# A change to a kernel

A Trainium2 kernel in raw Bass. Each change is traced through the code before it is run; then its result is given, and at the end why.

## The inputs

From the reference program:

~~~python
kernel_name = 'mk_decoder_postln_d1_seqx_r8_68d850'
~~~

The reference program's inputs, by name, type and shape:

~~~text
x: float32 [64, 64, 128]
ctx_768: float32 [64, 64, 96]
L0_attn_g1: float32 [128]
L0_attn_Wq: float32 [1024, 128]
L0_attn_Wkv: float32 [128, 128]
L0_attn_Wout: float32 [128, 1024]
L0_attn_g2: float32 [128]
L0_xattn_Wq: float32 [128, 1024]
L0_xattn_Wk: float32 [96, 1024]
L0_xattn_Wv: float32 [96, 1024]
L0_xattn_Wo: float32 [1024, 128]
L0_xattn_bo: float32 [128]
L0_ffn_Wr: float32 [8, 128]
L0_ffn_br: float32 [8]
L0_ffn_Wl1: float32 [8, 128, 512]
L0_ffn_bl1: float32 [8, 512]
L0_ffn_Wl2: float32 [8, 256, 128]
L0_ffn_bl2: float32 [8, 128]
L0_ffn_biases_N: float32 [8]
~~~

## The kernel

This version passes the check below. Parts that the changes do not touch are left out, as marked.

~~~python
from contextlib import ExitStack
import concourse.bass as bass
from concourse import mybir
F32 = mybir.dt.float32
F32R = mybir.dt.float32r
BF16 = mybir.dt.bfloat16
U32 = mybir.dt.uint32
ALU = mybir.AluOpType
ACT = mybir.ActivationFunctionType
AX = mybir.AxisListType
P = 128
D = 128
SEQ = 64
PB = P // SEQ
HEADS = 16
DH = 64
NBLK = HEADS * DH // P
HBLK = NBLK // 2
EPS = 1e-5
FUTURE = -32768.0
def later(t, n):
    return t >= n if isinstance(t, int) else True
def decoder(nc, x, ctxT, g1, wqT, wkvT, woutT, g2, xwq, xwk, xwvT, xwo, bo, wrT, br, wl1, bl1, wl2, bl2, bN, out, xbuf, zbuf):
    TOK = x.shape[0]
    T = TOK // P
# ... lines 26 to 32 left out
    W = NBLK * P
    HW = W // 2
# ... lines 35 to 41 left out
    ROW = D + 2
# ... lines 43 to 45 left out
    NVO = HEADS * D // HW
    HVO = HEADS // NVO
    ctx = ExitStack()
    with ctx:
        def sb(name, shape, dt=F32):
            return ctx.enter_context(nc.sbuf_tensor(name, shape, dt))
        def sem(name):
            return ctx.enter_context(nc.semaphore(name))
        bank = [ctx.enter_context(nc.psum_tensor(f"bank{i}", [P, 512], F32)) for i in range(8)]
        ident = sb("ident", [P, P])
        ident_b = sb("ident_b", [P, P], BF16)
        causal = sb("causal", [P, HEADS // 2, SEQ], BF16)
# ... lines 58 to 61 left out
        caps = sb("caps", [P, HEADS + 1])
        g1_sb = sb("g1_sb", [P, 1])
        g2_sb = sb("g2_sb", [P, D])
        bo_sb = sb("bo_sb", [P, D])
# ... lines 66 to 68 left out
        wq_hi, wq_lo = sb("wq_hi", [P, W], F32R), sb("wq_lo", [P, W], F32R)
        wkv_sb = sb("wkv_sb", [P, 2 * DH])
        arena = sb("arena", [P, 4 * W + DH])
        wout_sb = arena[:, 0:W].rearrange("p (a d) -> p a d", a=NBLK)
        qn = arena[:, W:2 * W]
        OT = arena[:, 2 * W:3 * W].rearrange("p (a q) -> p a q", a=NBLK)
        wide = arena[:, 3 * W:4 * W + DH]
        xwq_hi, xwk_hi = sb("xwq_hi", [P, W], F32R), sb("xwk_hi", [CD, W], F32R)
        xwq_lo, xwk_lo = sb("xwq_lo", [P, W], F32R), sb("xwk_lo", [CD, W], F32R)
        early = sb("early", [P, 2 * W])
        xwvT_sb = early[:, 0:NBLK * CD].rearrange("p (a c) -> p a c", a=NBLK)
        xwo_sb = early[:, W:2 * W].rearrange("p (a d) -> p a d", a=NBLK)
        sg = early[:, W:W + W // 2].rearrange("p (b h) -> p b h", b=2)
        vo_hi, vo_lo = sb("vo_hi", [CD, NVO, HW], F32R), sb("vo_lo", [CD, NVO, HW], F32R)
# ... lines 83 to 86 left out
        wl2_sb = sb("wl2_sb", [P, NE, NH, D])
        b2_sb = early[0:3, 0:W]
        b2_up = early[0:3, W:W + W // 2].bitcast(BF16)
        b2_part = sb("b2_part", [3, NE, D], BF16)
        part = sb("part", [3, 3])
        X = sb("X", [P, T, D])
# ... lines 93 to 96 left out
        xn = sb("xn", [P, 2, D])
        xs = sb("xs", [P, 2, D])
        yS = sb("yS", [P, D])
        yg = sb("yg", [P, D])
        vS = sb("vS", [P, 2, DH])
        xT = sb("xT", [P, 2, P])
        xT_hi, xT_lo = sb("xT_hi", [P, 2, P], F32R), sb("xT_lo", [P, 2, P], F32R)
        ssq = sb("ssq", [P, HEADS + 1])
        rq = sb("rq", [P, HEADS + 1])
# ... lines 106 to 111 stand in the diff
        PT = sb("PT", [P, W])
        L = sb("L", [P, HEADS])
        rL = sb("rL", [P, 2, HEADS])
        mx = sb("mx", [P, HEADS])
        st2 = sb("st2", [P, 6])
        mv2 = sb("mv2", [P, 2])
        ve2 = sb("ve2", [P, 1])
        rs2 = sb("rs2", [P, 1])
        r1 = sb("r1", [P, D])
        r2 = sb("r2", [P, D])
# ... lines 122 to 143 left out
        before = sb("before", [P, G + 1, NE], BF16)
# ... lines 145 to 169 left out
        pastB = PR[:, 0, 0:(J - J_A) * (NE - 1)].rearrange("p (j e) -> p j e", j=J - J_A)
        over = xn[:, :, :].rearrange("p a d -> p (a d)").rearrange("p (e t) -> p e t", e=NE)
        til_to = yS[:, 0:NE * NE].rearrange("p (a e) -> p a e", a=NE)
        xin = KBD[:, :, :, :, :].rearrange("p a b c d -> p (a b c d)")[:, 0:XB * ROW]\
            .rearrange("p (b d) -> p b d", b=XB)
        yb = PT[:, :].rearrange("p (b d) -> p b d", b=YB)
        gT = stage[:, :].rearrange("p (b h) -> p b h", b=2)
        VBD_z = VBD[:, :, :, :, :].rearrange("p a b c d -> p (a b c d)")
        z_pair = [v.rearrange("p (t k d) -> p t k d", t=2 * GT, k=K2) for v in (
            VBD_z[:, 0:2 * W], VBD_z[:, 2 * W:4 * W], PR[:, :, :].rearrange("p a w -> p (a w)"),
            QT[:, :, :, :].rearrange("p a b c -> p (a b c)"))]
# ... lines 181 to 192 left out
        for c in range(2):
            slices.append((wqT[:, c * HW:(c + 1) * HW], P, wq_hi[:, c * HW:(c + 1) * HW], wq_lo[:, c * HW:(c + 1) * HW]))
        for src, rows, hi, lo in ((xwq, P, xwq_hi, xwq_lo), (xwk, CD, xwk_hi, xwk_lo)):
            for c in range(2):
                cs = slice(c * HW, (c + 1) * HW)
                slices.append((src[:, cs], rows, hi[:, cs], lo[:, cs]))
        SELF_SPLITS, CROSS_SPLITS, ALL_SPLITS = 2, 6, len(slices)
        def staging(n):
# ... lines 201 to 207 stand in the diff
            "k", "kbd0", "kbd1", "kbd2", "kbd3", "u", "u0", "u1", "u2", "u3", "s", "max", "sub", "exp", "norm", "sum",
            "pT_ps", "pT", "y", "r", "rb", "z1", "zrstd", "x2")}
        f = {n: sem("f_" + n) for n in (
            "ids", "xg", "T_ps", "T", "sc_ps", "sc", "scored", "sh", "ex", "top", "picks", "picked", "before", "pos", "where",
            "slot_f", "slot", "pex", "gates", "gate", "b2", "sent0", "sent1", "tableA", "tableB")}
        hs = {n: sem("h_" + n) for n in (
            "x0", "x1", "x2", "x3", "w0", "w1", "w2", "w3", "T1", "xT", "L1", "b1_now", "silu", "gT",
            "L2", "y", "yb", "put0", "put1", "put2", "put3", "put4", "put5", "put6", "put7", "b1")}
        o = {n: sem("o_" + n) for n in (
            "z0", "z1", "z2", "z3", "z4", "z5", "z6", "z7", "sum", "stats", "mean", "var", "rstd", "nb", "yo", "out")}
# ... lines 218 to 274 left out
        def of_tile(fn, i, q, back):
            t = i - back
            if isinstance(t, int) and not 0 <= t < J:
# ... lines 278 to 282 left out
        def pool_copy(dst, src):
            one = ones[:, :]
            if len(src.shape) == 3:
                one = one.unsqueeze(2)
            return nc.gpsimd.tensor_tensor(dst, src, one.broadcast_to(list(src.shape)), ALU.mult)
# ... lines 288 to 290 left out
        def b_k(copy, eng, t, c):
# ... lines 292 to 294 left out
            for h in range(2):
                r = slice(h * DH, (h + 1) * DH)
                copy(KBD[r, :, :, 2 * c:2 * c + 2, r].rearrange("d p s a k -> d (p s) a k"),
                     bank[CHUNK_BANK[c]][r, :].rearrange("d (a s k) -> d s a k", a=2, k=SEQ))\
                    .then_inc(b[f"kbd{c}"], 1)
# ... lines 300 to 311 left out
        def stage_of(fn, i, p, back):
            t = i - back
            if isinstance(t, int) and not 0 <= t < T:
                return
            fn(t, (p - back) % 2)
        @block.sync
        def _(sp):
# ... lines 319 to 323 left out
            for n, (src, rows, _, _) in enumerate(slices):
# ... lines 325 to 327 left out
                if n == 1:
                    sp.dma_start(wout_sb[:, :, :], woutT).then_inc(w_out, 16)
# ... lines 330 to 332 left out
            sp.dma_start(xbuf.rearrange("(p a) d -> p a d", p=P),
                         blank[:, :].bitcast(F32).unsqueeze(1).broadcast_to([P, xbuf.shape[0] // P, ROW])).then_inc(w_ids, 16)
# ... lines 335 to 372 left out
        def _(pool):
# ... lines 374 to 376 left out
            nc.gpsimd.memset(ident[:, :], 1.0).then_inc(consts, 1)
            nc.gpsimd.memset(ones[:, :], 1.0)
            nc.gpsimd.memset(ident_b[:, :], 1.0)
            nc.gpsimd.memset(causal[:, :, :], 0.0).then_inc(consts, 1)
            nc.gpsimd.memset(mhalf[:, :], -0.5).then_inc(consts, 1)
            nc.gpsimd.memset(euler[:, :], 2.718281828459045).then_inc(consts, 1)
            nc.gpsimd.memset(caps[:, 0:HEADS], 16.0e12).then_inc(consts, 1)
            nc.gpsimd.memset(caps[:, HEADS:HEADS + 1], 1.0e12).then_inc(consts, 1)
# ... lines 385 to 396 left out
            pool.wait_ge(consts, 8 + PB)
# ... lines 398 to 405 left out
            nc.gpsimd.memset(blank[:, D:D + 1], NOWHERE).then_inc(consts, 1)
# ... lines 407 to 424 left out
            def norms(t, p):
                pool.wait_ge(a["ssq"], t + 1)
                if later(t, 1):
                    pool.wait_ge(a["cap"], t)
                nc.gpsimd.tensor_tensor(rq[:, :], ssq[:, :], mhalf[:, 0:HEADS + 1], ALU.pow).then_inc(a["pow"], 1)
            def weights(t, p):
                pool.wait_ge(a["sum"], 2 * t + 2)
                v = PR[:, p, :].rearrange("q (h k) -> q h k", k=SEQ)
                nc.gpsimd.tensor_tensor(v, v, rL[:, p, :].unsqueeze(2).broadcast_to([P, HEADS, SEQ]), ALU.mult)\
                  .then_inc(a["norm"], 1)
# ... lines 435 to 446 left out
            def body(i, p):
                if isinstance(i, int) and i == T - 1:
# ... lines 449 to 456 left out
            def b_weights(t, p):
                pool.wait_ge(b["sum"], 2 * t + 2)
                v = PR[:, p, :].rearrange("q (h k) -> q h k", k=SEQ)
                nc.gpsimd.tensor_tensor(v, v, rL[:, p, :].unsqueeze(2).broadcast_to([P, HEADS, SEQ]), ALU.mult)\
                  .then_inc(b["norm"], 1)
# ... lines 462 to 491 left out
            def route_ids(g):
# ... lines 493 to 496 left out
                nc.gpsimd.iota(xg[:, :, :, D:D + 1].bitcast(U32), pattern=[[1, K2], [K2, GT], [0, 1]],
# ... lines 498 to 511 left out
            def put(t, q):
                pool.wait_ge(hs["yb"], t + 1)
                at = bass.IndirectOffsetOnAxis(ap=xin[:, t % XB, D:D + 1].bitcast(U32), axis=0)
# ... lines 515 to 529 left out
        def _(act):
            def x_T(t, p):
                act.wait_ge(a["xT_ps"], t + 1)
                if later(t, 2):
                    act.wait_ge(a["q"], 2 * (t - 1))
                    act.wait_ge(a["xlo"], t - 1)
                nc.scalar.activation(xT[:, p, :], bank[0][:, 0:P], ACT.Copy, scale=g1_sb[:, 0:1]).then_inc(a["xT"], 1)
                act.wait_ge(a["xT"], t + 1)
                nc.scalar.activation(xT_hi[:, p, :], xT[:, p, :], ACT.Copy).then_inc(a["xhi"], 1)
            def vo_round(c):
# ... lines 540 to 574 stand in the diff
                    act.wait_ge(a["o"], 2 * t)
                v = PT[:, :].rearrange("k (s a q) -> k s a q", s=PB, a=NBLK)
                act.wait_ge(a["pT_ps"], 2 * t + c + 1)
                nc.scalar.activation(v[:, :, c * HBLK:(c + 1) * HBLK, :],
                                     bank[4 + c][:, :].rearrange("k (a s q) -> k s a q", a=HBLK, s=PB),
                                     ACT.Copy).then_inc(a["pT"], 1)
            def o_T(t, p, s):
                if later(t, 1):
# ... lines 583 to 595 stand in the diff
            act.wait_ge(w_in, 32)
            act.wait_ge(zeroed, 1)
            def body(i, p):
                if isinstance(i, int) and i == 0:
                    x_T(0, 0)
# ... lines 601 to 610 stand in the diff
                if isinstance(i, int) and i == 0:
                    for c in range(NVO):
                        vo_round(c)
            pipeline(act, body, A_FIRST, T - 1)
            def x_hi(t, p):
                act.wait_ge(b["xT_ps"], t - p + 2)
                if later(t, 2):
                    act.wait_ge(b["q"], 2 * (t - p))
                nc.scalar.activation(xT_hi[:, p, :], bank[x_bank(t)][:, p * P:(p + 1) * P], ACT.Copy)\
                  .then_inc(b["xhi"], 1)
            def c_hi(t, p):
# ... lines 622 to 624 left out
                nc.scalar.activation(cT_hi[:, p, :], cT[:, p, :], ACT.Copy).then_inc(b["chi"], 1)
# ... lines 626 to 630 left out
            def b_q(t, c):
# ... lines 632 to 634 left out
                nc.scalar.activation(QT[:, :, 2 * c:2 * c + 2, :],
                                     bank[CHUNK_BANK[c]][:, :].rearrange("d (a p q) -> d p a q", a=2, p=2),
                                     ACT.Copy).then_inc(b["qT"], 1)
            def b_exp(t, p, c):
                act.wait_ge(b["sub"], 2 * t + c + 1)
                v = PR[:, p, c * HW:(c + 1) * HW]
                nc.scalar.activation(v, v, ACT.Exp, scale=DH ** -0.5).then_inc(b["exp"], 1)
            def b_pT(t, p):
                if later(t, 1):
                    act.wait_ge(b["y"], t)
                for c in range(2):
                    act.wait_ge(b["pT_ps"], 2 * t + c + 1)
                    nc.scalar.activation(PT[:, c * HW:(c + 1) * HW], bank[4 + c][:, :], ACT.Copy)\
                      .then_inc(b["pT"], 1)
            def cross(i, p):
# ... lines 650 to 682 left out
                if isinstance(i, int) and i == 0:
# ... lines 684 to 693 left out
            def route_rows(g):
# ... lines 695 to 697 left out
                for k in range(K2):
                    nc.scalar.activation(xg[:, k, :, 0:D], X[:, g * GT:(g + 1) * GT, :], ACT.Copy).then_inc(f["xg"], 1)
            def route_T(g):
# ... lines 701 to 703 left out
                nc.scalar.activation(fT[:, :, :].rearrange("d a t -> d (a t)"), bank[T_bank(g)][:, :], ACT.Copy)\
                  .then_inc(f["T"], 1)
            def route_exp(g):
# ... lines 707 to 709 left out
                nc.scalar.activation(ex[:, :, :], sh[:, :, :], ACT.Exp).then_inc(f["ex"], 1)
# ... lines 711 to 713 left out
            act.wait_ge(b["zero"], 1)
            def x_copy(t, q):
# ... lines 716 to 718 left out
                nc.scalar.activation(xT[:, q % 2, :], bank[0][:, 0:P], ACT.Copy).then_inc(hs["xT"], 1)
# ... lines 720 to 728 left out
            def y_out(t, q):
# ... lines 730 to 732 left out
                nc.scalar.activation(yb[:, t % YB, :], bank[6 + q % 2][:, 0:D], ACT.Copy, scale=xin[:, t % XB, D + 1:ROW])\
# ... lines 734 to 745 left out
            for g in range(G):
                act.wait_ge(o["nb"], g + 1)
                for tt in range(GT):
                    m = nc.scalar.activation(X[:, g * GT + tt, :], bank[SUM_BANK[g]][:, tt * D:(tt + 1) * D], ACT.Identity,
                                             bias=fnb[:, g, tt:tt + 1], scale=frs[:, g, tt:tt + 1])
                m.then_inc(o["yo"], 1)
        @block.vector
# ... lines 753 to 761 stand in the diff
                V.tensor_copy(hi, staging(n)).then_inc(split, 1)
                dve.wait_ge(split, 2 * n + 1)
                V.tensor_tensor(lo, staging(n), hi.bitcast(F32), ALU.subtract).then_inc(split, 1)
            def vo_split(c):
                dve.wait_ge(b["vo_hi"], c + 1)
                V.tensor_tensor(vo_lo[:, c, :], bank[4 + c][0:CD, :], vo_hi[:, c, :].bitcast(F32), ALU.subtract)\
                 .then_inc(b["vo_lo"], 1)
# ... lines 769 to 774 left out
            def ln_b(t, p):
# ... lines 776 to 778 left out
                V.tensor_scalar(xn[:, p, :], X[:, bass.ds(t, 1), :].rearrange("q a d -> q (a d)"), mv[:, p, 0:1],
                                rs[:, p, :], ALU.subtract, ALU.mult).then_inc(a["xn"], 1)
            def x_lo(t, p):
                dve.wait_ge(a["xhi"], t + 1)
                V.tensor_tensor(xT_lo[:, p, :], xT[:, p, :], xT_hi[:, p, :].bitcast(F32), ALU.subtract)\
                  .then_inc(a["xlo"], 1)
            def sums(t, p):
                dve.wait_ge(a["sq"], 3 * (t + 1))
                if later(t, 1):
                    dve.wait_ge(a["pow"], t)
                V.tensor_reduce(ssq[:, :], wide[:, :].rearrange("q (h d) -> q h d", d=DH), AX.X, ALU.add)\
                 .then_inc(a["ssq"], 1)
            def normalise(t, p):
                dve.wait_ge(a["pow"], t + 1)
                if later(t, 1):
# ... lines 794 to 804 stand in the diff
                    hs = slice(c * HEADS // 2, (c + 1) * HEADS // 2)
                    V.tensor_tensor(qn[:, c * HW:(c + 1) * HW].rearrange("q (h d) -> q h d", d=DH),
# ... lines 807 to 812 stand in the diff
                    dve.wait_ge(a["o"], 2 * (t - 1))
                for s in range(PB):
                    for h in range(2):
                        v = V.tensor_copy(VBD[h * DH:(h + 1) * DH, p, s, 0, h * DH:(h + 1) * DH],
                                          vS[s * SEQ:(s + 1) * SEQ, p, :])
                v.then_inc(a["v"], 1)
            def softmax(t, p):
                dve.wait_ge(a["exp"], 2 * (t + 1))
                v = PR[:, p, :].rearrange("q (h k) -> q h k", k=SEQ)
                V.tensor_reduce(L[:, :], v, AX.X, ALU.add).then_inc(a["sum"], 1)
                dve.wait_ge(a["sum"], 2 * t + 1)
                V.reciprocal(rL[:, p, :], L[:, :]).then_inc(a["sum"], 1)
            def tail_a(t, p):
                dve.wait_ge(a["yS"], t + 1)
                V.bn_stats(st2[:, :], yS[:, :]).then_inc(a["y1"], 1)
# ... lines 828 to 831 left out
                V.scalar_tensor_tensor(out=yg[:, :], in0=yS[:, :], scalar=mv2[:, 0:1], in1=g2_sb[:, :],
                                       op0=ALU.subtract, op1=ALU.mult).then_inc(a["yn"], 1)
            def tail_b(t, p):
# ... lines 835 to 838 left out
                V.scalar_tensor_tensor(out=r1[:, :], in0=yg[:, :], scalar=rs2[:, :],
                                       in1=X[:, bass.ds(t, 1), :].rearrange("q a d -> q (a d)"),
                                       op0=ALU.mult, op1=ALU.add).then_inc(a["yr"], 1)
# ... lines 842 to 847 left out
            def tail_c(t, p):
                dve.wait_ge(a["zrstd"], t + 1)
                V.tensor_scalar(X[:, bass.ds(t, 1), :].rearrange("q a d -> q (a d)"), r1[:, :], mv3[:, 0:1],
                                rs3[:, :], ALU.subtract, ALU.mult).then_inc(a["x1"], 1)
# ... lines 852 to 857 left out
            def body(i, p):
                if isinstance(i, int) and i == 0:
                    x_lo(0, 0)
                if isinstance(i, int) and i == 3:
                    dve.wait_ge(x_rest, 16)
                    dve.wait_ge(w_out, 32)
                stage_of(ln_a, i, p, -1)
                stage_of(sums, i, p, 0)
                stage_of(tail_b, i, p, 4)
                stage_of(ln_b, i, p, -1)
                if isinstance(i, int) and 2 <= 2 * i + 1 < ALL_SPLITS:
# ... lines 869 to 876 stand in the diff
                    for c in range(NVO):
                        vo_split(c)
                if isinstance(i, int) and 2 * i + 2 < ALL_SPLITS:
                    split_slice(2 * i + 2)
            pipeline(dve, body, A_FIRST, T - 1)
            def x_lo2(t, p):
                dve.wait_ge(b["xhi"], t - p + 2)
# ... lines 884 to 893 left out
            def b_max(t, p, c):
                dve.wait_ge(b["s"], 2 * t + c + 1)
                v = bank[6][:, :].rearrange("q (h k) -> q h k", k=SEQ)
                V.tensor_reduce(mx[:, 0:HEADS // 2], v, AX.X, ALU.max).then_inc(b["max"], 1)
                dve.wait_ge(b["max"], 2 * t + c + 1)
                if later(t, 2):
                    dve.wait_ge(b["pT_ps"], 2 * (t - 1))
                V.tensor_tensor(PR[:, p, c * HW:(c + 1) * HW].rearrange("q (h k) -> q h k", k=SEQ), v,
                                mx[:, 0:HEADS // 2].unsqueeze(2).broadcast_to([P, HEADS // 2, SEQ]), ALU.subtract)\
                 .then_inc(b["sub"], 1)
            def b_sum(t, p):
                dve.wait_ge(b["exp"], 2 * (t + 1))
                V.tensor_reduce(L[:, :], PR[:, p, :].rearrange("q (h k) -> q h k", k=SEQ), AX.X, ALU.add)\
                 .then_inc(b["sum"], 1)
                dve.wait_ge(b["sum"], 2 * t + 1)
                V.reciprocal(rL[:, p, :], L[:, :]).then_inc(b["sum"], 1)
            def b_tail_a(t, p, bk=1):
                dve.wait_ge(b["y"], t + 1)
                V.tensor_tensor(r1[:, :], bank[bk][:, 0:D], X[:, bass.ds(t, 1), :].rearrange("q a d -> q (a d)"),
# ... lines 913 to 921 left out
            def b_tail_b(t, p):
                dve.wait_ge(b["zrstd"], t + 1)
                V.tensor_scalar(X[:, bass.ds(t, 1), :].rearrange("q a d -> q (a d)"), r2[:, :], mv3[:, 0:1],
                                rs3[:, :], ALU.subtract, ALU.mult).then_inc(b["x2"], 1)
            dve.wait_ge(w_cross, 16)
            def cross(i, p):
                if i == 1:
                    dve.wait_ge(a["pT_ps"], 2 * T)
                    dve.wait_ge(a["norm"], T)
# ... lines 931 to 974 left out
            V.tensor_scalar(before[:, 0, :], eoff[:, :], 1.0 / P, None, ALU.mult).then_inc(f["before"], 1)
            V.tensor_tensor(upto[:, :, :], iota8[:, :].unsqueeze(2).broadcast_to([P, NE, NE]),
                            iota8[:, :].unsqueeze(1).broadcast_to([P, NE, NE]), ALU.is_ge)
            def split_b2(n):
# ... lines 979 to 982 left out
                if n == 1:
                    dve.wait_ge(f["b2"], 1)
                    V.tensor_scalar(out_of, b2_up[:, :], part[:, 0:1], None, ALU.mult).then_inc(f["b2"], 1)
# ... lines 986 to 1000 left out
            def score_add(g):
# ... lines 1002 to 1005 left out
                V.tensor_tensor(sc[:, :, :], bank[score_bank(g)][:, 0:GT * NE].rearrange("p (a b) -> p a b", a=GT),
                                br_sb[:, :].unsqueeze(1).broadcast_to(shape), ALU.add).then_inc(f["sc"], 1)
# ... lines 1008 to 1044 left out
                V.tensor_tensor(before[:, g + 1, :], before[:, g, :], here[:, :], ALU.add).then_inc(f["before"], 1)
            def where_sum(g):
# ... lines 1047 to 1054 left out
                V.tensor_tensor(where[:, :, :, :], pick[:, :, :, :],
                                bank[place_bank(g)][:, GT * NE:2 * GT * NE].rearrange("p (a b) -> p a b", a=GT)
                                .unsqueeze(1).broadcast_to(shape), ALU.mult).then_inc(f["where"], 1)
# ... lines 1058 to 1082 left out
            def table_a_tiles():
                dve.wait_ge(f["tableA"], 1)
                V.tensor_tensor(over[:, :, :], n_tok[:, :].unsqueeze(2).broadcast_to([P, NE, T]),
                                steps_up[:, :].unsqueeze(1).broadcast_to([P, NE, T]), ALU.is_ge).then_inc(f["tableA"], 1)
# ... lines 1087 to 1091 left out
                V.tensor_tensor(til_to[:, :, :], n_rem[:, :].unsqueeze(1).broadcast_to([P, NE, NE]), upto[:, :, :],
                                ALU.mult).then_inc(f["tableA"], 1)
                dve.wait_ge(f["tableA"], 5)
                V.tensor_reduce(til_end[:, :], til_to[:, :, :], AX.X, ALU.add).then_inc(f["tableA"], 1)
            def table_a_done():
# ... lines 1097 to 1103 left out
                V.tensor_scalar(jump[:, :], n_rem[:, :], -float(P), float(CAP), ALU.mult, ALU.add).then_inc(f["tableA"], 1)
            def table_a_rows():
# ... lines 1106 to 1109 left out
                V.tensor_tensor(pastA[:, :, :], til_end[:, 0:NE - 1].unsqueeze(1).broadcast_to(shape),
                                tile_no[:, 0:n].unsqueeze(2).broadcast_to(shape), ALU.is_le).then_inc(f["tableA"], 1)
# ... lines 1112 to 1114 left out
                V.tensor_tensor(pastA[:, :, :], pastA[:, :, :], jump[:, 0:NE - 1].unsqueeze(1).broadcast_to(shape),
                                ALU.mult).then_inc(f["tableA"], 1)
# ... lines 1117 to 1120 left out
                V.scalar_tensor_tensor(out=row_f[:, tiles], in0=tile_no[:, 0:n], scalar=float(P), in1=row_f[:, tiles],
                                       op0=ALU.mult, op1=ALU.add).then_inc(f["tableA"], 1)
                dve.wait_ge(f["tableA"], 14)
                V.tensor_copy(row_tab[:, tiles], row_f[:, tiles]).then_inc(f["tableA"], 1)
            def table_b_tiles():
                dve.wait_ge(f["tableB"], 1)
                V.tensor_tensor(over[:, :, :], n_tok[:, :].unsqueeze(2).broadcast_to([P, NE, T]),
                                steps[:, :].unsqueeze(1).broadcast_to([P, NE, T]), ALU.is_gt).then_inc(f["tableB"], 1)
# ... lines 1129 to 1133 left out
            def table_b_ends():
                dve.wait_ge(f["tableB"], 4)
                V.tensor_tensor(til_to[:, :, :], n_rem[:, :].unsqueeze(1).broadcast_to([P, NE, NE]), upto[:, :, :],
                                ALU.mult).then_inc(f["tableB"], 1)
                dve.wait_ge(f["tableB"], 5)
                V.tensor_reduce(til_end[:, :], til_to[:, :, :], AX.X, ALU.add).then_inc(f["tableB"], 1)
            def table_b_jumps():
# ... lines 1141 to 1145 left out
                V.tensor_scalar(jump[:, :], jump[:, :], float(P), float(CAP), ALU.mult, ALU.add).then_inc(f["tableB"], 1)
            def table_b_rows():
# ... lines 1148 to 1151 left out
                V.tensor_tensor(pastB[:, :, :], til_end[:, 0:NE - 1].unsqueeze(1).broadcast_to(shape),
                                tile_no[:, 0:n].unsqueeze(2).broadcast_to(shape), ALU.is_le).then_inc(f["tableB"], 1)
            def table_b_sums():
# ... lines 1155 to 1160 left out
                V.tensor_tensor(pastB[:, :, :], pastB[:, :, :], jump[:, 0:NE - 1].unsqueeze(1).broadcast_to(shape),
                                ALU.mult).then_inc(f["tableB"], 1)
            def table_b_out():
                tiles = slice(J_A, J)
# ... lines 1165 to 1169 left out
                V.tensor_scalar(til_end[:, 0:1], n_done[:, 0:1], float(P), None, ALU.mult)
                V.scalar_tensor_tensor(out=row_f[:, tiles], in0=tile_no[:, 0:n], scalar=float(P), in1=row_f[:, tiles],
                                       op0=ALU.mult, op1=ALU.add).then_inc(f["tableB"], 1)
# ... lines 1173 to 1184 left out
            def gates(t, q):
# ... lines 1186 to 1189 left out
                for c in range(NH):
                    m = V.scalar_tensor_tensor(out=gT[:, q % 2, c * P:(c + 1) * P],
                                               in0=bank[2 + q % 2][:, (NH + c) * P:(NH + c + 1) * P],
                                               scalar=b1_now[:, q % 2, NH + c:NH + c + 1],
                                               in1=sg[:, q % 2, c * P:(c + 1) * P], op0=ALU.add, op1=ALU.mult)
# ... lines 1195 to 1226 left out
            def out_stats(g):
                dve.wait_ge(o["sum"], g + 1)
                for tt in range(GT):
                    m = V.bn_stats(fst[:, g, tt, :], bank[SUM_BANK[g]][:, tt * D:(tt + 1) * D])
# ... lines 1231 to 1237 left out
            def out_shift(g):
                dve.wait_ge(o["rstd"], g + 1)
                V.scalar_tensor_tensor(out=fnb[:, g, :], in0=fmv[:, g, :, 0], scalar=-1.0, in1=frs[:, g, :],
                                       op0=ALU.mult, op1=ALU.mult).then_inc(o["nb"], 1)
# ... lines 1242 to 1245 left out
            out_shift(G - 1)
        @block.tensor
        def _(pe):
            M = nc.tensor.matmul
            def three(out_, l_hi, l_lo, r_hi, r_lo):
                M(out_, l_hi, r_lo, start=True, stop=False)
                M(out_, l_lo, r_hi, start=False, stop=False)
# ... lines 1253 to 1304 stand in the diff
                    pe.wait_ge(a["qT"], 2 * T)
                else:
                    pe.wait_ge(a["qT"], 2 * (t + 1) + c + 1)
                for k in range(HBLK):
                    blk = c * HBLK + k
                    m = nc.tensor.transpose(bank[4 + c][:, k * P:(k + 1) * P], PR[:, p, blk * P:(blk + 1) * P],
                                            ident[:, :])
                m.then_inc(a["pT_ps"], 1)
# ... lines 1313 to 1333 stand in the diff
                pe.wait_ge(w_vo, 32)
                for c in range(NVO):
                    r = slice(c // 2 * DH, (c // 2 + 1) * DH)
                    for k in range(HVO):
                        blk = c % 2 * HVO + k
                        m = M(bank[4 + c][0:CD, k * D:(k + 1) * D], xwvT_sb[r, blk, :], xwo_sb[r, blk, :],
                              start=True, stop=True)
                    m.then_inc(b["vo"], 1)
            def body(i, p):
                if isinstance(i, int) and i == 0:
# ... lines 1344 to 1346 left out
                    pe.wait_ge(zeroed, 1)
                if isinstance(i, int) and i == 3:
                    pe.wait_ge(w_out, 32)
                stage_of(qkv, i, p, 0)
                if isinstance(i, int) and i == 0:
                    vo_product()
                if isinstance(i, int) and i == 1:
# ... lines 1354 to 1364 stand in the diff
            def bx_T(t, p):
                pe.wait_ge(b["xs"], t + 1)
                if p == 0 and later(t, 1):
                    pe.wait_ge(b["kbd3"], t)
                if isinstance(t, int) and t == 2:
                    pe.wait_ge(a["yS"], T)
                nc.tensor.transpose(bank[x_bank(t)][:, p * P:(p + 1) * P], xs[:, p, :], ident[:, :])\
                  .then_inc(b["xT_ps"], 1)
            def pair_product(t, c, hi, lo, r_hi, r_lo):
                for k in range(2):
                    s = slice((2 * c + k) * P, (2 * c + k + 1) * P)
# ... lines 1376 to 1383 left out
            def b_k(t, c):
                pe.wait_ge(b["clo"], t + 2)
                pe.wait_ge(b["qT"], 2 * t + c + 1)
                pair_product(t, c, xwk_hi, xwk_lo, cT_hi, cT_lo).then_inc(b["k"], 1)
            def b_uv(t, p, c):
                if p:
                    pe.wait_ge(b[f"u{c}"], t)
                else:
                    pe.wait_ge(b[f"kbd{c}"], t + 2)
                    if c == 3:
                        pe.wait_ge(b["xlo"], T if isinstance(t, int) and t + 2 >= T else t + 4)
                three(bank[CHUNK_BANK[c]][:, :], cT_hi[:, p, :], cT_lo[:, p, :], vo_hi[:, c, :], vo_lo[:, c, :])\
                    .then_inc(b["u"], 1)
            def b_s(t, p, c):
                pe.wait_ge(b["qT"], 2 * (t - p) + 2 * c + 2)
                for n in (2 * c, 2 * c + 1):
                    pe.wait_ge(b[f"kbd{n}"], t - p + 2)
                if later(t, 1) or c:
                    pe.wait_ge(b["sub"], 2 * t + c)
                for k in range(HBLK):
                    for s in range(PB):
                        m = M(bank[6][s * SEQ:(s + 1) * SEQ, k * P:(k + 1) * P],
                              QT[:, p, c * HBLK + k, s * SEQ:(s + 1) * SEQ], KBD[:, p, s, c * HBLK + k, :],
                              start=True, stop=True)
                m.then_inc(b["s"], 1)
            def b_pT(t, p):
                pe.wait_ge(b["norm"], t + 1)
                for c in range(2):
                    if later(t, 1):
                        pe.wait_ge(b["pT"], 2 * t)
                    for k in range(HBLK):
                        blk = c * HBLK + k
                        m = nc.tensor.transpose(bank[4 + c][:, k * P:(k + 1) * P], PR[:, p, blk * P:(blk + 1) * P],
                                                ident[:, :])
                    m.then_inc(b["pT_ps"], 1)
            def b_y(t, p, bk=1):
                pe.wait_ge(b["pT"], 2 * (t + 1))
# ... lines 1421 to 1424 left out
                for k in range(NBLK):
                    for s in range(PB):
                        m = M(bank[bk][s * SEQ:(s + 1) * SEQ, 0:D], PT[:, k * P + s * SEQ:k * P + (s + 1) * SEQ],
                              VBD[:, p, s, k, :], start=(k == 0), stop=(k == NBLK - 1))
                m.then_inc(b["y"], 1)
            def route_T(g):
# ... lines 1431 to 1433 left out
                for tt in range(GT):
                    m = nc.tensor.transpose(bank[T_bank(g)][:, tt * P:(tt + 1) * P], X[:, GT * g + tt, :], ident[:, :])
                m.then_inc(f["T_ps"], 1)
            def route_scores(g):
# ... lines 1438 to 1440 left out
                for tt in range(GT):
                    m = M(bank[score_bank(g)][:, tt * NE:(tt + 1) * NE], fT[:, tt, :], wr_sb[:, :], start=True, stop=True)
                m.then_inc(f["sc_ps"], 1)
            def route_places(g):
# ... lines 1445 to 1447 left out
                if g in (G_A - 1, G - 1):
                    pe.wait_ge(f["before"], g + 2)
                    M(bank[place_bank(g)][:, 2 * GT * NE:2 * GT * NE + NE], ones_b[:, :], before[:, g + 1, :],
                      start=True, stop=True)
                M(at, tri_b[:, :], picked[:, :, :], start=True, stop=False)
                for tt in range(GT - 1):
                    M(at[:, tt + 1:GT, :], ones_b[:, :], picked[:, tt:tt + 1, :].broadcast_to([P, GT - 1 - tt, NE]),
                      start=False, stop=False)
                M(at, ones_b[:, :], before[:, g, :].unsqueeze(1).broadcast_to([P, GT, NE]), start=False, stop=True)\
# ... lines 1457 to 1501 left out
            pe.wait_ge(a["kn"], T)
# ... lines 1503 to 1505 left out
            pe.wait_ge(a["oT"], 2 * (T - 1))
            pe.wait_ge(a["exp"], 2 * T)
            pe.wait_ge(split, 2 * CROSS_SPLITS)
            pe.wait_ge(b["zero"], 1)
            def x_T_slot(t, q):
# ... lines 1511 to 1513 left out
                if later(t, 1):
                    pe.wait_ge(hs["xT"], t)
                nc.tensor.transpose(bank[0][:, 0:P], xin[:, t % XB, 0:D], ident[:, :]).then_inc(hs["T1"], 1)
            def layer1(t, q):
                if t < 2:
                    pe.wait_ge(b[f"u{t + 1}"], T)
                pe.wait_ge(hs["xT"], t + 1)
# ... lines 1521 to 1523 left out
                for c in range(2 * NH):
                    m = M(bank[2 + q % 2][:, c * P:(c + 1) * P], w_now[:, q, c * P:(c + 1) * P], xT[:, q % 2, :],
                          start=True, stop=True)
                m.then_inc(hs["L1"], 1)
            def layer2(t, q):
# ... lines 1529 to 1532 left out
                for c in range(NH):
                    M(bank[6 + q % 2][:, 0:D], gT[:, q % 2, c * P:(c + 1) * P],
                          wl2_sb[:, bass.ds(e, 1), c, :].rearrange("h n d -> h (n d)"), start=(c == 0), stop=False)
                M(bank[6 + q % 2][:, 0:D], ones_b[0:3, :], b2_part[:, bass.ds(e, 1), :].rearrange("r n d -> r (n d)"),
# ... lines 1537 to 1553 left out
            def sum_free(g):
                n = SUM_BANK[g]
                if n == 0:
                    pe.wait_ge(hs["xT"], J)
                elif n == 1:
                    pe.wait_ge(f["where"], G)
                elif n in (2, 3):
                    pe.wait_ge(hs["gT"], J)
                elif n in (6, 7):
                    pe.wait_ge(hs["yb"], J)
            for g in range(G):
                sum_free(g)
                M(bank[SUM_BANK[g]][:, :], ident[:, :], X[:, g * GT:(g + 1) * GT, :].rearrange("q a d -> q (a d)"),
                  start=True, stop=False)
            for g in range(G):
                pe.wait_ge(o[f"z{g}"], 16)
                M(bank[SUM_BANK[g]][:, :], ident[:, :], z_group[g][:, :, 0, :], start=False, stop=False)
                M(bank[SUM_BANK[g]][:, :], ident[:, :], z_group[g][:, :, 1, :], start=False, stop=True).then_inc(o["sum"], 1)
def kernel(x, ctx_768, L0_attn_g1, L0_attn_Wq, L0_attn_Wkv, L0_attn_Wout, L0_attn_g2, L0_xattn_Wq, L0_xattn_Wk,
# ... lines 1573 to 1577 left out
    def lay(v, shape=None, order=None):
        v = np.asarray(v)
        if shape is not None:
            v = v.reshape(shape)
        if order is not None:
            v = v.transpose(order)
        return np.ascontiguousarray(v)
    B, S, width = x.shape
    NE, _, H2 = L0_ffn_Wl1.shape
    arrays = {
        "x": lay(x, (B * S, width)),
        "ctxT": lay(ctx_768, (B * S, -1), (1, 0)),
# ... lines 1590 to 1596 stand in the diff
        "xwvT": lay(L0_xattn_Wv, (-1, NBLK, P), (2, 1, 0)),
        "xwo": lay(L0_xattn_Wo, (NBLK, P, width), (1, 0, 2)),
        "bo": lay(L0_xattn_bo),
        "wrT": lay(L0_ffn_Wr, None, (1, 0)),
        "br": lay(L0_ffn_br),
        "wl1": lay(L0_ffn_Wl1, None, (1, 0, 2)),
        "bl1": lay(L0_ffn_bl1, (NE, H2 // P, P), (2, 0, 1)),
        "wl2": lay(L0_ffn_Wl2, (NE, H2 // 2 // P, P, width), (2, 0, 1, 3)),
        "bl2": lay(L0_ffn_bl2, (-1,)),
        "bN": lay(L0_ffn_biases_N),
# ... lines 1607 to 1609 left out
    out = nc.dram_tensor("out", (B * S, width), F32, kind="ExternalOutput").ap()
    rows = NE * B * S + 8 * P
    xbuf = nc.dram_tensor("xbuf", (rows, width + 2), F32, kind="Internal").ap()
    zbuf = nc.dram_tensor("zbuf", (2 * B * S, width), F32, kind="Internal").ap()
    decoder(nc, *args, out, xbuf, zbuf)
    r = run_bass_kernel_spmd(nc, [{f"in_{n}": v for n, v in arrays.items()}], core_ids=[0])
    return r.results[0]["out"].reshape(B, S, width)
~~~

## The check

Each version is built for the chip and then run in the instruction-level simulator with its race detector on. The run must end, and the outputs must be finite and agree with the reference within bounds. A version can fail by a data race, a semaphore race, a deadlock, NaN or inf, wrong values, a read of memory that it has not written, or a refusal by the build. The simulator fills memory that was never written with NaN and refuses most reads of bytes that still belong to an earlier tile. The race detector takes semaphore waits and drains, with what follows from them, as order. Queue order serves between TensorE's matmuls and transposes, except in the row-tile case below; on another engine it does not order a compute instruction's write after an earlier compute instruction's read, whatever the distance. It also counts as data races, when nothing orders them, two engines on one PSUM bank and 32-partition quadrant, reads included; two matmuls from different row tiles of one tiling mode into one bank and quadrant; and two Pool instructions in which different Q7 cores both read or both write the same 16 partitions, the cores being counted from each operand's start partition. A wait on an engine's compute instruction covers its earlier compute instructions. Most reads of SBUF or PSUM bytes last written under another tensor's name are refused, padding included.

## Change 1, to the kernel above

~~~diff
--- before.py
+++ after.py
@@ -106,6 +106,7 @@
         rinv = sb("rinv", [P, HEADS + 1])
         kn = sb("kn", [P, PB, DH])
         QT = sb("QT", [P, 2, NBLK, P])
+        kT = sb("kT", [P, 2, P])
         KBD = sb("KBD", [P, 2, PB, NBLK, P])
         VBD = sb("VBD", [P, 2, PB, NBLK, P])
         PR = sb("PR", [P, 2, W])
@@ -201,7 +202,7 @@
             return PT[:, n * HW:(n + 1) * HW] if n < SELF_SPLITS else stage[0:slices[n][1], :]
         a = {n: sem("a_" + n) for n in (
             "stats", "rstd", "xn", "xT_ps", "xT", "xhi", "xlo", "kv", "q", "sq", "vS", "v", "ssq", "pow",
-            "cap", "qn", "kn", "knT", "kbd", "qT_ps", "qT", "s", "exp", "sum", "norm", "pT_ps", "pT",
+            "cap", "qn", "kn", "knT", "kT", "qT_ps", "qT", "s", "exp", "sum", "norm", "pT_ps", "pT",
             "o", "oT", "y", "yS", "y1", "yrstd", "yn", "yr", "z1", "zrstd", "x1")}
         b = {n: sem("b_" + n) for n in (
             "vo", "vo_hi", "vo_lo", "zero", "ctx", "chi", "clo", "xs", "xT_ps", "xhi", "xlo", "q", "qT",
@@ -540,35 +541,31 @@
                 act.wait_ge(b["vo"], c + 1)
                 nc.scalar.activation(vo_hi[:, c, :], bank[4 + c][0:CD, :], ACT.Copy).then_inc(b["vo_hi"], 1)
             def squares(t, p):
-                act.wait_ge(a["kv"], t + 1)
                 if later(t, 1):
                     act.wait_ge(a["ssq"], t)
-                nc.scalar.activation(wide[:, W:W + DH], bank[1][:, 0:DH], ACT.Square).then_inc(a["sq"], 1)
-                if later(t, 2):
-                    act.wait_ge(a["v"], t - 1)
-                nc.scalar.activation(vS[:, p, :], bank[1][:, DH:2 * DH], ACT.Copy).then_inc(a["vS"], 1)
                 for c in range(2):
                     act.wait_ge(a["q"], 2 * t + c + 1)
                     nc.scalar.activation(wide[:, c * HW:(c + 1) * HW], bank[2 + c][:, :], ACT.Square)\
                       .then_inc(a["sq"], 1)
+                act.wait_ge(a["kv"], t + 1)
+                nc.scalar.activation(wide[:, W:W + DH], bank[1][:, 0:DH], ACT.Square).then_inc(a["sq"], 1)
+                if later(t, 2):
+                    act.wait_ge(a["v"], t - 1)
+                nc.scalar.activation(vS[:, p, :], bank[1][:, DH:2 * DH], ACT.Copy).then_inc(a["vS"], 1)
             def q_T(t, p):
-                act.wait_ge(a["knT"], t + 1)
                 if later(t, 2):
                     act.wait_ge(a["s"], 2 * (t - 1))
-                for h in range(2):
-                    r = slice(h * DH, (h + 1) * DH)
-                    k = nc.scalar.activation(KBD[r, p, :, 0, r], bank[7][r, 0:P].rearrange("d (s k) -> d s k", s=PB),
-                                             ACT.Copy)
-                k.then_inc(a["kbd"], 1)
                 for c in range(2):
                     act.wait_ge(a["qT_ps"], 2 * t + c + 1)
                     nc.scalar.activation(QT[:, p, c * HBLK:(c + 1) * HBLK, :].rearrange("d a q -> d (a q)"),
                                          bank[4 + c][:, :], ACT.Copy).then_inc(a["qT"], 1)
+                act.wait_ge(a["knT"], t + 1)
+                nc.scalar.activation(kT[:, p, :], bank[0][:, 2 * P:3 * P], ACT.Copy).then_inc(a["kT"], 1)
             def exp_half(t, p, c):
                 if later(t, 2):
                     act.wait_ge(a["pT_ps"], 2 * (t - 1))
                 act.wait_ge(a["s"], 2 * t + c + 1)
-                nc.scalar.activation(PR[:, p, c * HW:(c + 1) * HW], bank[6][:, :], ACT.Exp, scale=16.0)\
+                nc.scalar.activation(PR[:, p, c * HW:(c + 1) * HW], bank[6 + c][:, :], ACT.Exp, scale=16.0)\
                   .then_inc(a["exp"], 1)
             def p_T(t, p, c):
                 if later(t, 1):
@@ -583,13 +580,13 @@
                     act.wait_ge(a["y"], t)
                 act.wait_ge(a["o"], 2 * t + s + 1)
                 nc.scalar.activation(OT[:, :, s * SEQ:(s + 1) * SEQ],
-                                     bank[0 if s else 7][:, :].rearrange("d (a q) -> d a q", a=NBLK), ACT.Copy)\
+                                     bank[4 + s][:, :].rearrange("d (a q) -> d a q", a=NBLK), ACT.Copy)\
                   .then_inc(a["oT"], 1)
             def y_evac(t, p):
                 act.wait_ge(a["y"], t + 1)
                 if later(t, 1):
                     act.wait_ge(a["yn"], t)
-                nc.scalar.activation(yS[:, :], bank[0][:, 0:D], ACT.Copy).then_inc(a["yS"], 1)
+                nc.scalar.activation(yS[:, :], bank[0][:, P:2 * P], ACT.Copy).then_inc(a["yS"], 1)
             act.dma_start(xwvT_sb[:, :, :], xwvT).then_inc(w_vo, 16)
             act.dma_start(xwo_sb[:, :, :], xwo).then_inc(w_vo, 16)
             act.dma_start(cT[:, :, :], ctxT[:, 0:2 * P].rearrange("c (a t) -> c a t", a=2)).then_inc(b["ctx"], 16)
@@ -601,10 +598,10 @@
                 stage_of(squares, i, p, 0)
                 stage_of(q_T, i, p, 1)
                 stage_of(y_evac, i, p, 3)
-                stage_of(lambda t, q: exp_half(t, q, 0), i, p, 1)
                 stage_of(lambda t, q: p_T(t, q, 0), i, p, 2)
                 stage_of(lambda t, q: p_T(t, q, 1), i, p, 2)
                 stage_of(x_T, i, p, -1)
+                stage_of(lambda t, q: exp_half(t, q, 0), i, p, 1)
                 stage_of(lambda t, q: exp_half(t, q, 1), i, p, 1)
                 stage_of(lambda t, q: o_T(t, q, 0), i, p, 2)
                 stage_of(lambda t, q: o_T(t, q, 1), i, p, 2)
@@ -753,9 +750,8 @@
         def _(dve):
             V = nc.vector
             V.memset(seen[:, :], 0.0)
-            V.memset(KBD[:, :, :, 0, :], 0.0)
             V.memset(VBD[:, :, :, 0, :], 0.0).then_inc(zeroed, 1)
-            V.memset(KBD[:, :, :, 1:NBLK, :], 0.0).then_inc(b["zero"], 1)
+            V.memset(KBD[:, :, :, :, :], 0.0).then_inc(b["zero"], 1)
             def split_slice(n):
                 _, rows, hi, lo = slices[n]
                 dve.wait_ge(staged, 16 * max(n + 1, SELF_SPLITS))
@@ -794,11 +790,6 @@
                     dve.wait_ge(a["kn"], t)
                 V.tensor_tensor(rinv[:, :], rq[:, :], caps[:, :], ALU.min).then_inc(a["cap"], 1)
                 dve.wait_ge(a["cap"], t + 1)
-                dve.wait_ge(a["vS"], t + 1)
-                if later(t, 1):
-                    dve.wait_ge(a["knT"], t)
-                V.tensor_scalar(kn[:, :, :], bank[1][:, 0:DH].unsqueeze(1).broadcast_to([P, PB, DH]),
-                                rinv[:, HEADS:HEADS + 1], None, ALU.mult).then_inc(a["kn"], 1)
                 for c in range(2):
                     if later(t, 1):
                         dve.wait_ge(a["qT_ps"], 2 * t)
@@ -807,6 +798,11 @@
                                     bank[2 + c][:, :].rearrange("q (h d) -> q h d", d=DH),
                                     rinv[:, hs].unsqueeze(2).broadcast_to([P, HEADS // 2, DH]), ALU.mult)\
                      .then_inc(a["qn"], 1)
+                dve.wait_ge(a["vS"], t + 1)
+                if later(t, 1):
+                    dve.wait_ge(a["knT"], t)
+                V.tensor_scalar(kn[:, :, :], bank[1][:, 0:DH].unsqueeze(1).broadcast_to([P, PB, DH]),
+                                rinv[:, HEADS:HEADS + 1], None, ALU.mult).then_inc(a["kn"], 1)
             def v_bd(t, p):
                 dve.wait_ge(a["vS"], t + 1)
                 if later(t, 2):
@@ -869,8 +865,8 @@
                     split_slice(2 * i + 1)
                 stage_of(tail_a, i, p, 3)
                 stage_of(v_bd, i, p, 1)
+                stage_of(x_lo, i, p, -1)
                 stage_of(normalise, i, p, 0)
-                stage_of(x_lo, i, p, -1)
                 stage_of(softmax, i, p, 1)
                 stage_of(tail_c, i, p, 4)
                 if isinstance(i, int) and i == 0:
@@ -1253,52 +1249,52 @@
                 return M(out_, l_hi, r_hi, start=False, stop=True)
             def x_T(t, p):
                 pe.wait_ge(a["xn"], t + 1)
-                if later(t, 4):
-                    pe.wait_ge(a["yS"], t - 3)
-                elif t:
+                if later(t, 1):
                     pe.wait_ge(a["xT"], t)
                 nc.tensor.transpose(bank[0][:, 0:P], xn[:, p, :], ident[:, :]).then_inc(a["xT_ps"], 1)
             def qkv(t, p):
                 pe.wait_ge(a["xT"], t + 1)
-                if later(t, 1):
-                    pe.wait_ge(a["kn"], t)
-                M(bank[1][:, 0:2 * DH], xT[:, p, :], wkv_sb[:, :], start=True, stop=True).then_inc(a["kv"], 1)
                 pe.wait_ge(a["xlo"], t + 1)
-                if later(t, 1):
-                    pe.wait_ge(a["qn"], 2 * t)
                 for c in range(2):
+                    if later(t, 1):
+                        pe.wait_ge(a["qn"], 2 * (t - 1) + c + 1)
                     s = slice(c * HW, (c + 1) * HW)
                     three(bank[2 + c][:, :], xT_hi[:, p, :], xT_lo[:, p, :], wq_hi[:, s], wq_lo[:, s])\
                         .then_inc(a["q"], 1)
+                if later(t, 1):
+                    pe.wait_ge(a["kn"], t)
+                M(bank[1][:, 0:2 * DH], xT[:, p, :], wkv_sb[:, :], start=True, stop=True).then_inc(a["kv"], 1)
             def qk_T(t, p):
-                pe.wait_ge(a["kn"], t + 1)
-                if later(t, 2):
-                    pe.wait_ge(a["oT"], 2 * (t - 1))
-                elif t:
-                    pe.wait_ge(a["kbd"], t)
-                nc.tensor.transpose(bank[7][:, 0:P], kn[:, :, :].rearrange("q s d -> q (s d)"), ident[:, :])\
-                  .then_inc(a["knT"], 1)
                 for c in range(2):
                     pe.wait_ge(a["qn"], 2 * t + c + 1)
                     if later(t, 2):
-                        pe.wait_ge(a["pT"], 2 * (t - 2) + c + 1)
+                        pe.wait_ge(a["oT"], 2 * (t - 2) + c + 1)
                     for k in range(HBLK):
                         blk = c * HBLK + k
                         m = nc.tensor.transpose(bank[4 + c][:, k * P:(k + 1) * P], qn[:, blk * P:(blk + 1) * P],
                                                 ident[:, :])
                     m.then_inc(a["qT_ps"], 1)
-            def scores(t, p, c):
-                pe.wait_ge(a["kbd"], t + 1)
-                pe.wait_ge(a["qT"], 2 * t + c + 1)
-                if later(t, 1) or c:
-                    pe.wait_ge(a["exp"], 2 * t + c)
-                M(bank[6][:, :], ident_b[:, :], causal[:, :, :].rearrange("q h k -> q (h k)"), start=True, stop=False)
-                for k in range(HBLK):
-                    for s in range(PB):
-                        m = M(bank[6][s * SEQ:(s + 1) * SEQ, k * P:(k + 1) * P],
-                              QT[:, p, c * HBLK + k, s * SEQ:(s + 1) * SEQ], KBD[:, p, s, 0, :],
-                              start=False, stop=(k == HBLK - 1))
-                m.then_inc(a["s"], 1)
+                pe.wait_ge(a["kn"], t + 1)
+                if later(t, 1):
+                    pe.wait_ge(a["kT"], t)
+                nc.tensor.transpose(bank[0][:, 2 * P:3 * P], kn[:, :, :].rearrange("q s d -> q (s d)"), ident[:, :])\
+                  .then_inc(a["knT"], 1)
+            def scores(t, p):
+                pe.wait_ge(a["kT"], t + 1)
+                pe.wait_ge(a["qT"], 2 * t + 2)
+                if later(t, 1):
+                    pe.wait_ge(a["exp"], 2 * t)
+                for h in range(2):
+                    M(bank[6 + h][:, :], ident_b[:, :], causal[:, :, :].rearrange("q h k -> q (h k)"), start=True, stop=False)
+                for k in range(NBLK):
+                    for h in range(2):
+                        r = slice(h * DH, (h + 1) * DH)
+                        for s in range(PB):
+                            m = M(bank[6 + h][s * SEQ:(s + 1) * SEQ, k * SEQ:(k + 1) * SEQ],
+                                  QT[r, p, k, s * SEQ:(s + 1) * SEQ], kT[r, p, s * SEQ:(s + 1) * SEQ],
+                                  start=False, stop=(k == NBLK - 1))
+                        if k == NBLK - 1:
+                            m.then_inc(a["s"], 1)
             def p_T(t, p, c):
                 pe.wait_ge(a["norm"], t + 1)
                 if isinstance(t, int) and t + 1 >= T:
@@ -1313,21 +1309,14 @@
             def values(t, p, s):
                 pe.wait_ge(a["pT"], 2 * (t + 1))
                 pe.wait_ge(a["v"], t + 1)
-                if s and isinstance(t, int) and t >= T - 3:
-                    pe.wait_ge(a["xT"], T)
-                    pe.wait_ge(a["yS"], t)
-                elif s:
-                    pe.wait_ge(a["xT"], t + 4)
-                elif isinstance(t, int) and t == T - 1:
-                    pe.wait_ge(a["oT"], 2 * t)
-                else:
-                    pe.wait_ge(a["kbd"], t + 2)
-                M(bank[0 if s else 7][:, :], VBD[:, p, s, 0, :], PT[:, s * HW:(s + 1) * HW], start=True, stop=True)\
+                M(bank[4 + s][:, :], VBD[:, p, s, 0, :], PT[:, s * HW:(s + 1) * HW], start=True, stop=True)\
                     .then_inc(a["o"], 1)
             def project(t, p):
                 pe.wait_ge(a["oT"], 2 * (t + 1))
+                if later(t, 1):
+                    pe.wait_ge(a["yS"], t)
                 for k in range(NBLK):
-                    m = M(bank[0][:, 0:D], OT[:, k, :], wout_sb[:, k, :], start=(k == 0), stop=(k == NBLK - 1))
+                    m = M(bank[0][:, P:2 * P], OT[:, k, :], wout_sb[:, k, :], start=(k == 0), stop=(k == NBLK - 1))
                 m.then_inc(a["y"], 1)
             pe.wait_ge(consts, 11)
             def vo_product():
@@ -1354,11 +1343,10 @@
                     pe.wait_ge(b["vo_lo"], NVO)
                 stage_of(qk_T, i, p, 1)
                 stage_of(project, i, p, 3)
-                stage_of(lambda t, q: scores(t, q, 0), i, p, 1)
                 stage_of(lambda t, q: p_T(t, q, 0), i, p, 2)
                 stage_of(lambda t, q: p_T(t, q, 1), i, p, 2)
                 stage_of(x_T, i, p, -1)
-                stage_of(lambda t, q: scores(t, q, 1), i, p, 1)
+                stage_of(scores, i, p, 1)
                 stage_of(lambda t, q: values(t, q, 0), i, p, 2)
                 stage_of(lambda t, q: values(t, q, 1), i, p, 2)
             pipeline(pe, body, A_FIRST, T - 1)
@@ -1590,7 +1578,7 @@
         "g1": lay(L0_attn_g1),
         "wqT": lay(L0_attn_Wq, None, (1, 0)),
         "wkvT": lay(L0_attn_Wkv, None, (1, 0)),
-        "woutT": lay(L0_attn_Wout, (width, NBLK, P), (2, 1, 0)),
+        "woutT": lay(L0_attn_Wout, (width, NBLK // 2, 2, 2, DH), (2, 4, 3, 1, 0)).reshape(P, NBLK, width),
         "g2": lay(L0_attn_g2),
         "xwq": lay(L0_xattn_Wq),
         "xwk": lay(L0_xattn_Wk),
~~~

### Trace

1. The diff in order:
- New SBUF `kT` [P, 2, P], 1 KiB per partition.
- Semaphore "kbd" in `a` is replaced by "kT".
- ACT `squares`: the q squares now precede the kv square and the `vS` copy.
- ACT `q_T`: the copies into `KBD` go. `QT` is written first, then `kT` from `bank[0][:, 2P:3P]`.
- ACT `exp_half` reads `bank[6 + c]`, `o_T` reads `bank[4 + s]`, and `y_evac` reads `bank[0][:, P:2P]`.
- ACT body: `exp_half` 0 moves behind `x_T`.
- DVE: one memset over all of `KBD`; `kn` after `qn`; `x_lo` before `normalise`.
- PE `x_T`: the yS wait goes. `qkv`: q precedes kv.
- PE `qk_T`: `knT` comes last, into bank 0. `scores` uses 64-row tiles into banks 6 and 7. `values` uses banks 4 and 5 and loses its waits. `project` uses bank 0 columns P:2P and waits yS >= t.
- PE body: a single `scores` stage after `x_T`.
- Host: `woutT` is permuted.

2. Head order. `scores` puts block k, half h, at columns `k * SEQ` of bank 6+h, so PR column h*512 + k*64 holds head 2k+h. A 128-wide block c*4+kk, half j, then holds head 4kk+2j+c. The host reshape gives axes (w, kk, j, c, d), and the order (2, 4, 3, 1, 0) gives row j*64+d and block c*4+kk. The same head comes out. Sums in `L` and `rL` follow PR's own order, so the values agree.

3. Is the score operand right? `kn` holds two copies of k, so its transpose has k over d in rows 0:64 and again in 64:128. `QT[r, p, k, ...]` against `kT[r, p, ...]` contracts 64 rows that both start at h*64. The output is 64 partitions at s*64. Both operands share start partitions, which is legal.

4. Do two row tiles meet in one bank? Row tile h writes only bank 6+h, and the two s tiles use different quadrants. The causal product is a full-array instruction with `start=True`, and it sets the bits of all 512 columns before the adds. `vo_product` used rows 64:128 in bank 6, but at i = 1 PE waits `b["vo_lo"]` for NVO before any `scores`. No clash.

5. Score release. `scores(t)` waits exp >= 2t, so both halves of t-1 have been read. The s increments come from the last matmul of h=0 and then of h=1. `exp_half` c waits 2t+c+1 and reads bank 6+c, which is finished by then. ACT reading bank 6 beside PE in bank 7 is two different banks.

6. Banks 4 and 5. `qk_T(t)` waits oT >= 2(t-2)+c+1, covering `o_T(t-2)`, the last reader. `p_T(i-2)` waits qT up to `2 * (t + 1) + c + 1`, which is the copy of tile i-1. `values(t)` waits pT >= 2(t+1), so the PT copies have left the banks. These hold.

7. `kT` slots. `q_T(t)` waits s >= 2(t-1), so `scores(t-2)` is done with slot t%2 before the write. `scores(t)` waits kT >= t+1. Closed by those two waits.

8. kv and q. `qkv` waits qn >= 2(t-1)+c+1. The ACT square of the same bank precedes that through sq, ssq, pow and cap. For bank 1, `kn` waits vS >= t+1, and `qkv` waits kn >= t. Both are ordered.

9. Bank 0 now serves three uses: x^T in 0:P, y in P:2P, k^T in 2P:3P. Disjoint columns do not help: the Trainium skill's PSUM page says a collision goes by bank and 32-partition quadrant, and each of these accesses covers all four quadrants. Every PE write must therefore be ordered with every ACT read of the bank. PE in iteration i runs `qkv(i)`, `qk_T(i-1)`, `project(i-3)`, `p_T(i-2)`, `x_T(i+1)`, `scores(i-1)`, `values(i-2)`. ACT runs `squares(i)`, `q_T(i-1)`, `y_evac(i-3)`, `p_T(i-2)`, `x_T(i+1)`, exps, `o_T(i-2)`.

10. Is the `knT` write of tile i-1 safe? `qkv(i)` waited xT >= i+1, the ACT `x_T(i)` of iteration i-1. That covers the earlier `kT(i-2)` and `y_evac(i-4)` on ACT. This write is ordered.

11. Is `project(i-3)`, directly behind it, ordered with ACT's `kT(i-1)` copy? Take i = 3. PE transposes `kn` of tile 2 into bank 0 and raises knT to 3. ACT waits `a["knT"], t + 1` = 3 and reads `bank[0][:, 2 * P:3 * P]`. PE goes on to `project(0)`: it waits oT >= 2, which is `o_T(0)` in ACT iteration 2, before this copy. `later(0, 1)` is false for an integer 0, so there is no yS wait. It then writes `bank[0][:, P:2 * P]` with eight matmuls. Nothing waits kT >= 3 before `scores(2)`, which comes later on PE. The copy waits only for the transpose, so PE write and ACT read of bank 0 are unordered.

12. A middle trip, i = 6: `project(3)` waits oT >= 8 and yS >= 3, that is `y_evac(2)` in ACT iteration 5. `kT(5)` of ACT iteration 6 is covered by neither. The same pair is open on every such trip. All lines of `project` and `knT` are printed, and the two stages stand next to each other in the body.

13. `x_T(i+1)` too. It waits xn >= i+2 and xT >= i+1. At i = 1 it writes bank 0 for tile 2 while `kT(0)` may be read: xT >= 2 is from ACT iteration 0. Some of the `ln_b` waits are left out, so this earlier pair rests partly on unseen lines. From i = 3, `y_evac(i-3)` is likewise not covered, since the removed `a["yS"], t - 3` wait has no successor. In iteration i, `p_T` covers only the qT copies, which precede the `kT` copy on ACT.

14. Remaining places. Semaphore counts fit: knT, kT and kn rise once per tile, and s rises twice. No wait points backwards in a cycle: `scores` needs kT, which needs knT, issued earlier on PE. Whether left-out lines still name `a["kbd"]` cannot be told.

15. Ranking. The bank 0 conflict between PE's `x_T` or `project` and ACT's `kT` copy comes in the first trips, and no wait orders the `project` pair on any schedule. Values would be right otherwise, and no deadlock shows. The forecast is a data race report on PSUM bank 0.

Verdict before the run: it fails with a data race (chance of passing: 4 in 100).

### Result

The version failed with a data race.

~~~text
PsumBankConflict: PSUM bank conflict (core 0): PE WRITE(bank0) and the earlier Activation READ(bank0) both use PSUM bank 0, partitions 0-31, and nothing orders them: the earlier instruction is Activation instruction #22 and engine PE is only synchronized with Activation instructions through #18.
Prior Instruction I-2339 : ACT Activation wait:S[a_knT]>=1 out=[dt.float32@kT_set:[[256, 128], [1, 128]]] in=[dt.float32@bank0_set+256:[[512, 128], [1, 128]], 0, 1, 0] func=ActivationFunctionType.Copy  update:S[a_kT]++1
Current Instruction I-8823 :  PE Matmult wait:S[a_xT]>=2 out=[dt.float32@bank0_set:[[512, 128], [1, 128]]] in=[dt.float32@ident_set:[[128, 128], [1, 128]], dt.float32@xn_set:[[256, 128], [1, 128]]] start_tensor_calc=True stop_tensor_calc=True is_transpose=True tile_size=(128, 128) tile_position=(0, 0)  update:S[a_xT_ps]++1
~~~

## Trying a fix

Step 13 found it: `x_T(2)` on PE waits only `a_xT` >= 2, while the ACT copy waiting `a_knT` >= 1 is `kT(0)` in bank 0. PE is synchronized through ACT #18, not #22. Steps 11 and 12 name the same slip in `project`; both need waits.

~~~diff
--- before.py
+++ after.py
@@ -1250,5 +1250,9 @@
             def x_T(t, p):
                 pe.wait_ge(a["xn"], t + 1)
-                if later(t, 1):
+                if later(t, 4):
+                    pe.wait_ge(a["yS"], t - 3)
+                elif t > 1:
+                    pe.wait_ge(a["kT"], t - 1)
+                elif t:
                     pe.wait_ge(a["xT"], t)
                 nc.tensor.transpose(bank[0][:, 0:P], xn[:, p, :], ident[:, :]).then_inc(a["xT_ps"], 1)
@@ -1314,4 +1318,5 @@
             def project(t, p):
                 pe.wait_ge(a["oT"], 2 * (t + 1))
+                pe.wait_ge(a["kT"], T if isinstance(t, int) and t + 3 >= T else t + 3)
                 if later(t, 1):
                     pe.wait_ge(a["yS"], t)
~~~

`project(i-3)` now follows the copy `kT(i-1)`. `x_T(i+1)` follows `y_evac(i-3)`, or `kT(i-1)` in the first trips, and so every earlier ACT read of bank 0. Each awaited copy needs only earlier PE work, and the count is capped at T, so no deadlock is expected. The main risk is the hand-over to the cross phase, where left-out waits may not cover the new readers of banks 4 to 7. Chance of passing: 72 in 100.

The patched version passed the check.

The pass confirms that the patched waits order bank 0 in the simulator; it was not run on a chip. The patch cures the fault and gives up the overlap of `project` and `x_T` with ACT's copies out of bank 0. No run tested the `project` wait or the `yS` wait alone. "waits only `a_xT` >= 2" is false: `x_T` also waits `a["xn"], t + 1`, which did not cover the copy.

## Why change 1 failed

The rule: two engines on one PSUM bank and 32-partition quadrant need an order, disjoint columns included. The check states it, and so does the Trainium skill's PSUM page. Before the change k^T stood in bank 7, which `x_T` never wrote, and `a["yS"], t - 3` ordered `x_T` behind the y read. On a chip an overlap would raise `PSUM_COLLISION`, and the page measured wrong data in colliding reads, so harm is real; a chip was not run.

The trace in hindsight. Steps 9 and 13 decided it. Step 13 leaned partly on left-out `ln_b` waits; the message settles that they do not cover the `kT` copy. Step 11's `project(0)` against `kT(2)` is a sibling that stands in the printed lines. Step 13's `y_evac` pair is one too, unless the left-out `ln_b` waits cover it. The failing run stopped before either. The patched version orders both. Step 1 is false in "loses its waits": `values` keeps pT and v, and loses only the xT, yS, oT and kbd ones. The patched version's pass bears out step 2's head order and step 15's remark that the values would be right otherwise.

To carry over. When a change packs a further result into a PSUM bank already in use, list every engine access to that bank and find, for each two accesses by different engines that share a 32-partition quadrant, reads included, the waits or drains that order them, since disjoint columns do not separate them.
